# A change to a kernel

A Trainium2 kernel in raw Bass for eight cores. Each change is traced through the code before it is run; then its result is given, and at the end why.

## The inputs

From the reference program:

~~~python
kernel_name = 'mk_macaron_d1_jaxref_1024_85dbb9'
def setup_inputs(seed: int = 0):
    np.random.seed(seed)
    _w = jnp.asarray
    def _L0_attn_setup():
        import jax, jax.numpy as jnp
        import numpy as np
        key = jax.random.key(seed)
        kx, kt = jax.random.split(key)
        b, n, d = (4, 4096, 1024)
        x = jax.random.normal(kx, (b, n, d), dtype=jnp.float32)
        t = jax.random.normal(kt, (n, d), dtype=jnp.float32)
        return {'x': x, 't': t}
    _L0_attn_in = _L0_attn_setup()
    def _L0_ffn_setup():
        import jax, jax.numpy as jnp
        import numpy as np
        DIM = 1024
        HIDDEN = 3072
        SCALE = 1.0 / 127.0
        def _dequant(w_int, dtype):
            return w_int.astype(dtype) * jnp.asarray(SCALE, dtype)
        key = jax.random.key(seed)
        k_x, k_g, k_u, k_d = jax.random.split(key, 4)
        x = jax.random.normal(k_x, (4, 2048, DIM), dtype=jnp.float32)
        w_gate = jax.random.randint(k_g, (HIDDEN, DIM), -127, 128, dtype=jnp.int32)
        w_up = jax.random.randint(k_u, (HIDDEN, DIM), -127, 128, dtype=jnp.int32)
        w_down = jax.random.randint(k_d, (DIM, HIDDEN), -127, 128, dtype=jnp.int32)
        return {'x': x, 'w_gate': w_gate, 'w_up': w_up, 'w_down': w_down}
    _L0_ffn_in = _L0_ffn_setup()
    _d = {
        "L0_attn_x": _L0_attn_in["x"],
        "L0_attn_t": _L0_attn_in["t"],
        "L0_ffn_w_gate": _L0_ffn_in["w_gate"],
        "L0_ffn_w_up": _L0_ffn_in["w_up"],
        "L0_ffn_w_down": _L0_ffn_in["w_down"],
    }
    _x0 = _d["L0_attn_x"]
    _d["L0_attn_x"] = jax.random.normal(jax.random.fold_in(jax.random.key(seed), 1), (8, 8192, 1024), dtype=_x0.dtype)
    del _x0
    return _d
~~~

## The kernel

This version passes the check below.

~~~python
import contextlib
import math
import numpy as np
import ml_dtypes
import concourse.bass as bass
import concourse.mybir as mybir
from concourse.bass_utils import run_bass_kernel_spmd
F32 = mybir.dt.float32
BF16 = mybir.dt.bfloat16
I32 = mybir.dt.int32
AF = mybir.ActivationFunctionType
ALU = mybir.AluOpType
SEQ, DIM, HID, KLEN = 8192, 1024, 3072, 4096
P = 128
SCALE = float(np.float32(1.0 / 127.0))
EPS = 1e-5
MAGIC = 0x5F3759DF
NTILE = SEQ // P
NBLK = NTILE // 4
NCH = DIM // P
NHT = HID // P
NGRP = NCH
NFFT, NS, NR = 12288, 48, 96
S1E = P // 8
S2E = NS // 4
I1E = P // 8
I2E = 16
WCH = 4
def _host_constants():
    p = np.arange(P)
    n1p = 2 * (p & 63) + (p >> 6)
    s = np.arange(NS)
    n = np.arange(P)
    ang = 2 * np.pi * np.outer(p & 63, s + 0.5) / NR
    c_f = np.concatenate([np.cos(ang), -np.sin(ang)], axis=1)
    g = np.exp(-2j * np.pi * (n1p[:, None, None] * (s[None, :, None] + 0.5) / NFFT
                              + n1p[:, None, None] * n[None, None, :] / P))
    c_g = np.stack([g.real, g.imag], axis=2)
    a = 2 * np.pi * np.outer(n, n) / P
    c_w = np.concatenate([np.cos(a), np.sin(a)], axis=1)
    th = 2 * np.pi * (s[:, None, None] + 0.5) * (n[None, :, None] + 128 * np.arange(64)[None, None, :]) / NFFT
    c_h = np.zeros((P, P, 64))
    c_h[0:NS], c_h[NS:NR] = (2.0 / NFFT) * np.cos(th), (-2.0 / NFFT) * np.sin(th)
    return {k: np.ascontiguousarray(v.reshape(P, -1)).astype(ml_dtypes.bfloat16)
            for k, v in (("c_f", c_f), ("c_g", c_g), ("c_w", c_w), ("c_h", c_h))}
class Step:
    def __init__(self, sem):
        self.sem, self.n = sem, 0
    def up(self, ins):
        ins.then_inc(self.sem, 1)
        self.n += 1
class Kernel:
    def __init__(self):
        nc = self.nc = bass.Bass("TRN2", target_bir_lowering=False)
        d = nc.dram_tensor
        self.xw = d("xw", [NTILE, P, DIM], F32, kind="ExternalInput").ap()
        self.tw = d("tw", [NGRP, 2, 32, 64 * P], F32, kind="ExternalInput").ap()
        self.w_h = {k: d("w" + k, [P, NHT * DIM], I32, kind="ExternalInput").ap() for k in "gud"}
        self.c_in = {k: d(k, list(v.shape), BF16, kind="ExternalInput").ap()
                     for k, v in _host_constants().items()}
        self.out_h = d("out", [NTILE, P, DIM], F32, kind="ExternalOutput").ap()
        self.s_w = {k: d("s_w" + k, [P, NHT * DIM], BF16, kind="Internal").ap() for k in "gud"}
        self.s_that = d("s_that", [NGRP, P, 2 * NS * P], BF16, kind="Internal").ap()
        self.s_x1 = d("s_x1", [NGRP, P, 64, P], BF16, kind="Internal").ap()
        self.s_win = d("s_win", [NGRP, P, 64, P], BF16, kind="Internal").ap()
        self.s_x2 = d("s_x2", [NTILE, P, DIM], BF16, kind="Internal").ap()
        self.place()
    def at(self, name, cols, dtype, off):
        size = cols * (2 if dtype == BF16 else 4)
        assert off % 64 == 0 and off >= 17408 and off + size <= 229368, (name, off, size)
        return self.nc.alloc_sbuf_tensor_at(name, [P, cols], dtype, offset=off).ap()
    def place(self):
        self.w = {"g": self.at("wg_sb", NHT * DIM, BF16, 17408),
                  "u": self.at("wu_sb", NHT * DIM, BF16, 66560),
                  "d": self.at("wd_sb", NHT * DIM, BF16, 115712)}
        self.hid = self.at("hid", NHT * 512, BF16, 164864)
        self.xb = [self.at("xb0", 4 * DIM, BF16, 203776), self.at("xb1", 4 * DIM, BF16, 189440)]
        self.lnout = [self.at(f"lnout{i}", DIM, BF16, 197632 + 2048 * i) for i in range(3)]
        self.res = [self.at(f"res{i}", 512, F32, 197632 + 2048 * i) for i in range(3)]
        self.ln = self.at("ln", 4 * DIM, BF16, 211968)
        self.xnT = self.at("xnT", NCH * 512, BF16, 220160)
        self.bst = [self.at("bst0", 4 * 12, F32, 228352), self.at("bst1", 4 * 12, F32, 228544)]
        self.mv = [self.at("mv0", 8, F32, 228736), self.at("mv1", 8, F32, 228800)]
        self.rs = [self.at("rs0", 4, F32, 228864), self.at("rs1", 4, F32, 228928)]
        self.var = [self.at("var0", 4, F32, 228992), self.at("var1", 4, F32, 229056)]
        self.tmp = [self.at("tmp0", 4, F32, 229120), self.at("tmp1", 4, F32, 229184)]
        self.tg = self.at("tg_sb", NS * 2 * P, BF16, 115712)
        self.tf = self.at("tf_sb", NR, BF16, 140288)
        self.twin = self.at("twin", 64 * P, BF16, 140480)
        self.tB = self.at("tB", P * 3 * NS, BF16, 156864)
        self.tX = [self.at(f"tX{i}", 2048, BF16, 193792 + 4096 * i) for i in (0, 1)]
        self.g = self.at("g_sb", NS * 2 * P, BF16, 17408)
        self.f = self.at("f_sb", NR, BF16, 41984)
        self.B = self.at("B", P * 3 * NS, BF16, 42176)
        self.win = self.at("win", 64 * P, BF16, 79040)
        self.T = [self.at(f"T{i}", 2048, BF16, 95424 + 4096 * i) for i in range(3)]
        self.X = [self.at(f"X{i}", 2048, BF16, 107712 + 4096 * i) for i in (0, 1)]
        self.pq = [self.at("pq0", 2048, BF16, 115904), self.at("pq1", 2048, BF16, 120000)]
        self.Z = self.at("Z", P * P, BF16, 124096)
        self.x1 = self.at("x1", 64 * P, BF16, 156864)
        self.yh = self.at("yh", 3 * NS * P + 64 * P, BF16, 173248)
        self.wi = self.at("wi_sb", 2 * P, BF16, 226496)
    def build(self):
        nc = self.nc
        with contextlib.ExitStack() as st:
            self.pair = [st.enter_context(nc.psum_tensor(f"pair{i}", [P, 1024], F32)) for i in range(4)]
            self.pb = [self.pair[i // 2][:, (i % 2) * 512:(i % 2 + 1) * 512] for i in range(8)]
            def sem(name):
                return st.enter_context(nc.semaphore(name))
            self.vs = sem("vec_step")
            self.tc_in, self.t_in = sem("tc_in"), sem("t_in")
            self.t_s1, self.t_s1v, self.t_s1s = sem("t_s1"), sem("t_s1v"), sem("t_s1s")
            self.t_neg, self.c_neg = sem("t_neg"), sem("c_neg")
            self.t_s2, self.t_s2v, self.t_s2s = sem("t_s2"), sem("t_s2v"), sem("t_s2s")
            self.th_out = [sem("th_out0"), sem("th_out1")]
            self.w_in = {k: [sem(f"w{k}_in{q}") for q in range(WCH)] for k in "gud"}
            self.w_back = {k: [sem(f"w{k}_back{q}") for q in range(WCH)] for k in "gud"}
            self.w_dump = sem("w_dump")
            self.fs = {}
            for t in ("f1", "f3"):
                self.fs[t] = {k: sem(t + k) for k in (
                    "x_in0", "x_in1", "ln", "tr", "gate", "up", "silu", "hid", "down", "ev",
                    "o0", "o1", "o2", "x1_out", "l2")}
            self.c_cst, self.c_hw = sem("c_cst"), sem("c_hw")
            self.win_in, self.x1_in, self.x2_out = sem("win_in"), sem("x1_in"), sem("x2_out")
            self.th_in = [sem(f"th_in{i}") for i in range(3)]
            self.c_s1, self.c_b = sem("c_s1"), sem("c_b")
            self.c_s2, self.c_x, self.c_mul = sem("c_s2"), sem("c_x"), sem("c_mul")
            self.c_i1, self.c_zv, self.c_zs = sem("c_i1"), sem("c_zv"), sem("c_zs")
            self.c_i2, self.c_x2 = sem("c_i2"), sem("c_x2")
            with nc.Block() as block:
                block.tensor(self.tensor_program)
                block.vector(self.vector_program)
                block.scalar(self.scalar_program)
                block.gpsimd(self.gpsimd_program)
                block.sync(self.sync_program)
        return nc
    def gpsimd_program(self, g):
        s = self.fs["f1"]
        for grp in range(NGRP):
            if grp:
                g.wait_ge(self.t_s1, S1E * grp)
            for l in (0, 1):
                g.dma_start(out=self.twin[64 * l:64 * l + 32, :], in_=self.tw[grp, l, :, :]).then_inc(self.t_in, 16)
            if grp == 0:
                self.load_x(g, 0)
            if grp < WCH:
                self.cast_weight(g, "g", grp)
                self.cast_weight(g, "u", grp)
        for half in (0, 1):
            g.wait_ge(self.th_out[half], 16 * 3 * NGRP)
        self.load_x(g, 1)
        for q in range(WCH):
            self.cast_weight(g, "d", q)
        for i in range(2, NBLK):
            g.wait_ge(s["x1_out"], 64 * (i - 1))
            g.wait_ge(s["l2"], 4 * (i - 1))
            self.load_x(g, i)
        for grp in range(NGRP):
            if grp == 0:
                g.wait_ge(s["x1_out"], 64 * NBLK)
                g.wait_ge(s["down"], 8 * NBLK)
            else:
                g.wait_ge(self.x2_out, 16 * grp)
            g.dma_start(out=self.x1[:, :], in_=self.s_x1[grp, :, :, :].rearrange("p j c -> p (j c)")
                        ).then_inc(self.x1_in, 16)
            g.wait_ge(self.c_x2, I2E * (grp + 1))
            g.dma_start(out=self.s_x2.rearrange("j p d -> p j d")[:, :, grp * P:(grp + 1) * P],
                        in_=self.x1.rearrange("p (j c) -> p j c", j=64)).then_inc(self.x2_out, 16)
    def load_x(self, g, i):
        g.dma_start(out=self.xb[i % 2].rearrange("p (j c) -> p j c", j=4),
                    in_=self.xw[4 * i:4 * i + 4, :, :].rearrange("j p c -> p j c")
                    ).then_inc(self.fs["f1"]["x_in%d" % (i % 2)], 16)
    def cast_weight(self, g, k, q):
        n = NHT * DIM // WCH
        g.dma_start(out=self.w[k][:, q * n:(q + 1) * n], in_=self.w_h[k][:, q * n:(q + 1) * n]
                    ).then_inc(self.w_in[k][q], 16)
    def sync_program(self, sy):
        sy.dma_start(out=self.tg[:, :], in_=self.c_in["c_g"][:, :]).then_inc(self.tc_in, 16)
        sy.dma_start(out=self.tf[:, :], in_=self.c_in["c_f"][:, :]).then_inc(self.tc_in, 16)
        for grp in range(NGRP):
            for ck in range(6):
                sy.wait_ge(self.t_s2v, 6 * grp + ck + 1)
                sy.wait_ge(self.t_s2s, 6 * grp + ck + 1)
                sy.dma_start(out=self.s_that[grp, :, ck * 2048:(ck + 1) * 2048], in_=self.tX[ck % 2][:, :]
                             ).then_inc(self.th_out[ck % 2], 16)
            if grp == 0:
                self.transposes(sy, "f1", 0)
        self.ffn_sync(sy, "f1")
        self.conv_sync(sy)
        self.ffn_sync(sy, "f3")
        s = self.fs["f3"]
        for slot in range(3):
            sy.wait_ge(s["o%d" % slot], 16 * ((8 * NBLK - slot + 2) // 3))
    def transposes(self, sy, tag, i):
        s = self.fs[tag]
        xt = self.xnT.rearrange("p (c s) -> p c s", c=NCH)
        if i:
            sy.wait_ge(s["up"], NHT * i)
        for k in range(4):
            sy.wait_ge(s["ln"], 4 * i + k + 1)
            sy.dma_start_transpose(xt[:, :, k * P:(k + 1) * P], self.ln[:, k * DIM:(k + 1) * DIM]
                                   ).then_inc(s["tr"], 16)
    def ffn_sync(self, sy, tag):
        s = self.fs[tag]
        f1 = tag == "f1"
        if not f1:
            self.load_x2(sy, 0)
            self.load_x2(sy, 1)
            self.transposes(sy, tag, 0)
        for i in range(NBLK):
            if f1 and i:
                self.store_ln2(sy, i - 1)
            if f1 and i == 1:
                n = NHT * DIM // WCH
                for k in "gud":
                    for q in range(WCH):
                        sy.wait_ge(self.w_in[k][q], 16)
                        sy.dma_start(out=self.s_w[k][:, q * n:(q + 1) * n], in_=self.w[k][:, q * n:(q + 1) * n]
                                     ).then_inc(self.w_dump, 16)
            if i + 1 < NBLK:
                self.transposes(sy, tag, i + 1)
            for k in range(8):
                m = 8 * i + k
                if f1 and k % 2 == 1:
                    j = 4 * i + k // 2
                    sy.wait_ge(s["ev"], m + 1)
                    sy.dma_start(out=self.s_x1.rearrange("g p j c -> p j g c")[:, j, :, :],
                                 in_=self.xb[i % 2][:, (k // 2) * DIM:(k // 2 + 1) * DIM].rearrange(
                                     "p (g c) -> p g c", g=NGRP)).then_inc(s["x1_out"], 16)
                if not f1:
                    sy.wait_ge(s["ev"], m + 1)
                    sy.dma_start(out=self.out_h[4 * i + k // 2, :, (k % 2) * 512:(k % 2 + 1) * 512],
                                 in_=self.res[m % 3][:, :]).then_inc(s["o%d" % (m % 3)], 16)
            if not f1 and i + 2 < NBLK:
                self.load_x2(sy, i + 2)
        if f1:
            self.store_ln2(sy, NBLK - 1)
    def load_x2(self, sy, i):
        sy.dma_start(out=self.xb[i % 2].rearrange("p (j d) -> p j d", j=4),
                     in_=self.s_x2[4 * i:4 * i + 4, :, :].rearrange("j p d -> p j d")).then_inc(self.fs["f3"]["x_in%d" % (i % 2)], 16)
    def store_ln2(self, sy, i):
        s = self.fs["f1"]
        for k in range(4):
            m = 4 * i + k
            sy.wait_ge(s["l2"], m + 1)
            sy.dma_start(out=self.s_win.rearrange("g p j c -> p j g c")[:, m, :, :],
                         in_=self.lnout[m % 3].rearrange("p (g c) -> p g c", g=NGRP)).then_inc(s["o%d" % (m % 3)], 16)
    def conv_sync(self, sy):
        s = self.fs["f1"]
        sy.wait_ge(self.w_dump, 16 * 3 * WCH)
        sy.dma_start(out=self.g[:, :], in_=self.c_in["c_g"][:, :]).then_inc(self.c_cst, 16)
        sy.dma_start(out=self.f[:, :], in_=self.c_in["c_f"][:, :]).then_inc(self.c_cst, 16)
        for slot in range(3):
            sy.wait_ge(s["o%d" % slot], 16 * ((4 * NBLK - slot + 2) // 3))
        self.load_win(sy, 0)
        sy.wait_ge(s["down"], 8 * NBLK)
        sy.wait_ge(s["tr"], 64 * NBLK)
        for ck in range(3):
            self.load_that(sy, 0, ck)
        sy.dma_start(out=self.yh[:, 3 * NS * P:], in_=self.c_in["c_h"][:, :]).then_inc(self.c_hw, 16)
        sy.dma_start(out=self.wi[:, :], in_=self.c_in["c_w"][:, :]).then_inc(self.c_hw, 16)
        sy.wait_ge(self.c_s1, S1E)
        self.load_win(sy, 1)
        for grp in range(NGRP):
            for ck in range(3, 6):
                sy.wait_ge(self.c_mul, 6 * grp + ck - 2)
                self.load_that(sy, grp, ck)
            if grp + 1 < NGRP:
                for ck in range(3):
                    sy.wait_ge(self.c_mul, 6 * grp + ck + 4)
                    self.load_that(sy, grp + 1, ck)
            if grp + 2 < NGRP:
                sy.wait_ge(self.c_s1, S1E * (grp + 2))
                self.load_win(sy, grp + 2)
        n = NHT * DIM // WCH
        sy.wait_ge(self.c_s2, S2E * NGRP)
        for q in range(WCH):
            sy.dma_start(out=self.w["g"][:, q * n:(q + 1) * n], in_=self.s_w["g"][:, q * n:(q + 1) * n]
                         ).then_inc(self.w_back["g"][q], 16)
        sy.wait_ge(self.c_mul, 6 * NGRP)
        for q in range(WCH):
            sy.dma_start(out=self.w["u"][:, q * n:(q + 1) * n], in_=self.s_w["u"][:, q * n:(q + 1) * n]
                         ).then_inc(self.w_back["u"][q], 16)
        sy.wait_ge(self.c_i2, I2E * NGRP)
        sy.wait_ge(self.x2_out, 16 * NGRP)
        for q in range(WCH):
            sy.dma_start(out=self.w["d"][:, q * n:(q + 1) * n], in_=self.s_w["d"][:, q * n:(q + 1) * n]
                         ).then_inc(self.w_back["d"][q], 16)
    def load_win(self, sy, grp):
        sy.dma_start(out=self.win[:, :], in_=self.s_win[grp, :, :, :].rearrange("p j c -> p (j c)")
                     ).then_inc(self.win_in, 16)
    def load_that(self, sy, grp, ck):
        sy.dma_start(out=self.T[ck % 3][:, :], in_=self.s_that[grp, :, ck * 2048:(ck + 1) * 2048]
                     ).then_inc(self.th_in[ck % 3], 16)
    def tensor_program(self, t):
        t.wait_ge(self.tc_in, 32)
        for grp in range(NGRP):
            self.t_group_tensor(t, grp)
        self.ffn_tensor(t, "f1")
        t.wait_ge(self.c_cst, 32)
        self.s1_tensor(t, 0)
        t.wait_ge(self.c_hw, 32)
        for grp in range(NGRP):
            self.s2_tensor(t, grp)
            if grp + 1 < NGRP:
                self.s1_tensor(t, grp + 1)
            self.inverse_tensor(t, grp)
        self.ffn_tensor(t, "f3")
    def t_group_tensor(self, t, grp):
        winv = self.twin.rearrange("p (j c) -> p j c", j=64)
        Bv = self.tB.rearrange("p (a k c) -> p a k c", a=3, c=P)
        gv = self.tg.rearrange("p (s a q) -> p s a q", s=NS, a=2)
        t.wait_ge(self.t_in, 32 * (grp + 1))
        for e in range(S1E):
            pb = self.pair[2 + e % 2]
            u = S1E * grp + e
            if u >= 2:
                t.wait_ge(self.t_s1s if e % 2 == 0 else self.t_s1v, (u - 2) // 2 + 1)
            for c in range(8 * e, 8 * e + 8):
                o = (c % 8 // 4) * 512 + c % 4 * NR
                for l in (0, 1):
                    ins = t.matmul(pb[64 * l:64 * l + 64, o:o + NR], winv[64 * l:64 * l + 32, :, c],
                                   self.tf[64 * l:64 * l + 32, :], start=True, stop=True,
                                   tile_position=(64 * l, 64 * l))
            ins.then_inc(self.t_s1, 1)
        for e in range(S2E):
            u = S2E * grp + e
            if e in (0, 3):
                t.wait_ge(self.t_neg, 2 * grp + (1 if e == 0 else 2))
            if u >= 2:
                t.wait_ge(self.t_s2s if e % 2 == 0 else self.t_s2v, (u - 2) // 2 + 1)
            self.s2_matmuls(t, self.pair[e % 2], gv, Bv, e).then_inc(self.t_s2, 1)
    def s2_matmuls(self, t, pb, gv, Bv, e):
        for sq in range(4):
            k = 4 * e + sq
            o = pb[:, 256 * sq:256 * sq + 256]
            t.matmul(o, gv[:, k, 0, :], Bv[:, 1:3, k, :], start=True, stop=False)
            ins = t.matmul(o, gv[:, k, 1, :], Bv[:, 0:2, k, :], start=False, stop=True)
        return ins
    def ffn_tensor(self, t, tag):
        s = self.fs[tag]
        f1 = tag == "f1"
        w_in = self.w_in if f1 else self.w_back
        wg = self.w["g"].rearrange("p (h c q) -> p h c q", h=NHT, c=NCH)
        wu = self.w["u"].rearrange("p (h c q) -> p h c q", h=NHT, c=NCH)
        wd = self.w["d"].rearrange("p (h d) -> p h d", h=NHT)
        xt = self.xnT.rearrange("p (c s) -> p c s", c=NCH)
        hid = self.hid.rearrange("p (h s) -> p h s", h=NHT)
        pg, pu, pd = self.pb[0:2], self.pb[2:4], self.pb[4:8]
        if f1:
            t.wait_ge(self.t_s1s, S1E // 2 * NGRP)
            t.wait_ge(self.t_s1v, S1E // 2 * NGRP)
            t.wait_ge(self.t_s2s, S2E // 2 * NGRP)
            t.wait_ge(self.t_s2v, S2E // 2 * NGRP)
        else:
            t.wait_ge(self.c_zs, I1E // 2 * NGRP)
            t.wait_ge(self.c_zv, I1E // 2 * NGRP)
            t.wait_ge(self.c_x2, I2E * NGRP)
        for i in range(NBLK):
            t.wait_ge(s["tr"], 64 * (i + 1))
            for ht in range(NHT):
                n = i * NHT + ht
                q = ht % 2
                if i == 0 and ht % 6 == 0:
                    t.wait_ge(w_in["g"][ht // 6], 16)
                if n >= 2:
                    t.wait_ge(s["silu"], n - 1)
                for c in range(NCH):
                    ins = t.matmul(pg[q][:, :], wg[:, ht, c, :], xt[:, c, :], start=(c == 0), stop=(c == NCH - 1))
                ins.then_inc(s["gate"], 1)
                if i == 0 and ht % 6 == 0:
                    t.wait_ge(w_in["u"][ht // 6], 16)
                if n >= 2:
                    t.wait_ge(s["hid"], n - 1)
                for c in range(NCH):
                    ins = t.matmul(pu[q][:, :], wu[:, ht, c, :], xt[:, c, :], start=(c == 0), stop=(c == NCH - 1))
                ins.then_inc(s["up"], 1)
            for k in range(8):
                m = 8 * i + k
                tt, dh = k // 2, k % 2
                if m >= 4:
                    t.wait_ge(s["ev"], m - 3)
                for hc in range(NHT):
                    if i == 0 and k == 0 and hc % 6 == 0:
                        t.wait_ge(w_in["d"][hc // 6], 16)
                    if k == 0 and hc == NHT - 2:
                        t.wait_ge(s["hid"], NHT * (i + 1))
                    ins = t.matmul(pd[k % 4][:, :], hid[:, hc, tt * P:(tt + 1) * P],
                                   wd[:, hc, dh * 512:(dh + 1) * 512], start=(hc == 0), stop=(hc == NHT - 1))
                ins.then_inc(s["down"], 1)
    def s1_tensor(self, t, grp):
        winv = self.win.rearrange("p (j c) -> p j c", j=64)
        t.wait_ge(self.win_in, 16 * (grp + 1))
        if grp == 0:
            t.wait_ge(self.fs["f1"]["ev"], 8 * NBLK)
        if grp >= 2:
            t.wait_ge(self.c_x2, I2E * (grp - 1))
        for e in range(S1E):
            pb = self.pair[2 + e % 2]
            if e >= 2:
                t.wait_ge(self.c_b, S1E * grp + e - 1)
            for c in range(8 * e, 8 * e + 8):
                o = (c % 8 // 4) * 512 + c % 4 * NR
                for l in (0, 1):
                    ins = t.matmul(pb[64 * l:64 * l + 64, o:o + NR], winv[64 * l:64 * l + 64, :, c],
                                   self.f[64 * l:64 * l + 64, :], start=True, stop=True,
                                   tile_position=(64 * l, 64 * l))
            ins.then_inc(self.c_s1, 1)
    def s2_tensor(self, t, grp):
        Bv = self.B.rearrange("p (a k c) -> p a k c", a=3, c=P)
        gv = self.g.rearrange("p (s a q) -> p s a q", s=NS, a=2)
        for e in range(S2E):
            if e in (0, 3):
                t.wait_ge(self.c_neg, 2 * grp + (1 if e == 0 else 2))
            if e >= 2:
                t.wait_ge(self.c_x, S2E * grp + e - 1)
            self.s2_matmuls(t, self.pair[e % 2], gv, Bv, e).then_inc(self.c_s2, 1)
    def inverse_tensor(self, t, grp):
        hv = self.yh[0:NR, 3 * NS * P:].rearrange("p (n q) -> p n q", n=P)
        zv = self.Z.rearrange("p (n c) -> p n c", c=P)
        t.wait_ge(self.c_mul, 6 * (grp + 1))
        for e in range(I1E):
            pb = self.pair[e % 2]
            if e >= 2:
                t.wait_ge(self.c_zs if e % 2 == 0 else self.c_zv, I1E // 2 * grp + (e - 2) // 2 + 1)
            for cq in range(8):
                c = 8 * e + cq
                o = pb[:, cq * P:(cq + 1) * P]
                t.matmul(o, self.yh[:, 3 * NS * c + NS:3 * NS * c + NS + P], self.wi[:, 0:P], start=True, stop=False)
                ins = t.matmul(o, self.yh[:, 3 * NS * c:3 * NS * c + P], self.wi[:, P:2 * P], start=False, stop=True)
            ins.then_inc(self.c_i1, 1)
        t.wait_ge(self.c_zs, I1E // 2 * (grp + 1))
        t.wait_ge(self.c_zv, I1E // 2 * (grp + 1))
        if grp + 1 < NGRP:
            t.wait_ge(self.c_b, S1E * (grp + 2))
        else:
            t.wait_ge(self.c_x2, I2E * grp)
        for e in range(I2E):
            pb = self.pb[4 + e % 4]
            if e >= 4:
                t.wait_ge(self.c_x2, I2E * grp + e - 3)
            for jq in range(4):
                for l in (0, 1):
                    n1 = 2 * (4 * e + jq) + l
                    ins = t.matmul(pb[64 * l:64 * l + 64, jq * P:(jq + 1) * P], hv[:, n1, :], zv[0:NR, n1, :],
                                   start=True, stop=True, tile_position=(0, 64 * l))
            ins.then_inc(self.c_i2, 1)
    def vector_program(self, v):
        st = Step(self.vs)
        for grp in range(NGRP):
            for e in range(1, S1E, 2):
                v.wait_ge(self.t_s1, S1E * grp + e + 1)
                self.s1_copy(v.tensor_copy, self.tB, e).then_inc(self.t_s1v, 1)
            v.wait_ge(self.t_s1v, S1E // 2 * (grp + 1))
            v.wait_ge(self.t_s1s, S1E // 2 * (grp + 1))
            self.negate(v, self.tB, self.t_neg)
            for e in range(1, S2E, 2):
                ck = e // 2
                u = 3 * grp + ck // 2
                v.wait_ge(self.t_s2, S2E * grp + e + 1)
                if u:
                    v.wait_ge(self.th_out[ck % 2], 16 * u)
                self.s2_copy(v.tensor_copy, self.tX[ck % 2], e).then_inc(self.t_s2v, 1)
            if grp == 0:
                self.first_norm(v, "f1", st)
        self.ffn_vector(v, "f1", st)
        for grp in range(NGRP):
            self.conv_vector(v, grp, st)
        v.wait_ge(self.x2_out, 16 * NGRP)
        self.first_norm(v, "f3", st)
        self.ffn_vector(v, "f3", st)
    def s1_copy(self, copy, B, e):
        return copy(B[:, NS * P:].rearrange("p (k b c) -> p k b c", k=NR, c=4)[:, :, 2 * e:2 * e + 2, :],
                    self.pair[2 + e % 2].rearrange("p (b w) -> p b w", b=2)[:, :, 0:4 * NR].rearrange(
                        "p b (c k) -> p k b c", c=4))
    def negate(self, v, B, sem):
        for a, b in ((0, 12 * P), (12 * P, NS * P)):
            v.tensor_scalar(B[:, a:b], B[:, 2 * NS * P + a:2 * NS * P + b], -1.0, None, ALU.mult).then_inc(sem, 1)
    def i1_copy(self, copy, e):
        return copy(self.Z[0:NR, :].rearrange("p (n c) -> p n c", c=P)[:, :, 8 * e:8 * e + 8],
                    self.pair[e % 2][0:NR, :].rearrange("p (c n) -> p n c", c=8))
    def s2_copy(self, copy, X, e):
        return copy(X.rearrange("p (c r s) -> p c r s", c=P, r=2)[:, :, :, 4 * (e % 2):4 * (e % 2) + 4],
                    self.pair[e % 2].rearrange("p (s r c) -> p c r s", s=4, r=2))
    def tile_stats(self, v, st, x, which, k):
        b = self.bst[which][:, 12 * k:12 * k + 12]
        st.up(v.bn_stats(b[:, 0:6], x[:, k * DIM:k * DIM + 512]))
        st.up(v.bn_stats(b[:, 6:12], x[:, k * DIM + 512:(k + 1) * DIM]))
        v.wait_ge(self.vs, st.n)
        st.up(v.bn_aggr(self.mv[which][:, 2 * k:2 * k + 2], b))
    def rsqrt(self, v, st, which):
        mv = self.mv[which].rearrange("p (k two) -> p k two", two=2)
        vv, y, tmp = self.var[which], self.rs[which], self.tmp[which]
        v.wait_ge(self.vs, st.n)
        st.up(v.tensor_scalar(vv[:, :], mv[:, :, 1], 1.0, EPS, ALU.mult, ALU.add))
        v.wait_ge(self.vs, st.n)
        st.up(v.tensor_single_scalar(y.bitcast(I32), vv.bitcast(I32), 1, ALU.logical_shift_right))
        v.wait_ge(self.vs, st.n)
        st.up(v.tensor_scalar(y.bitcast(I32), y.bitcast(I32), -1, MAGIC, ALU.mult, ALU.add))
        for _ in range(3):
            v.wait_ge(self.vs, st.n)
            st.up(v.tensor_mul(tmp, y, y))
            v.wait_ge(self.vs, st.n)
            st.up(v.scalar_tensor_tensor(tmp, tmp, -0.5, vv, ALU.mult, ALU.mult))
            v.wait_ge(self.vs, st.n)
            st.up(v.scalar_tensor_tensor(y, tmp, 1.5, y, ALU.add, ALU.mult))
        v.wait_ge(self.vs, st.n)
    def apply(self, v, out, x, which, k):
        return v.tensor_scalar(out, x[:, k * DIM:(k + 1) * DIM], self.mv[which][:, 2 * k:2 * k + 1],
                               self.rs[which][:, k:k + 1], ALU.subtract, ALU.mult)
    def first_norm(self, v, tag, st):
        s = self.fs[tag]
        v.wait_ge(s["x_in0"], 16)
        for k in range(4):
            self.tile_stats(v, st, self.xb[0], 0, k)
        self.rsqrt(v, st, 0)
        for k in range(4):
            self.apply(v, self.ln[:, k * DIM:(k + 1) * DIM], self.xb[0], 0, k).then_inc(s["ln"], 1)
    def ffn_vector(self, v, tag, st):
        s = self.fs[tag]
        f1 = tag == "f1"
        def ln2(i, k):
            m = 4 * i + k
            if m >= 3:
                v.wait_ge(s["o%d" % (m % 3)], 16 * (m // 3))
            self.apply(v, self.lnout[m % 3][:, :], self.xb[i % 2], 1, k).then_inc(s["l2"], 1)
        for i in range(NBLK):
            xn = self.xb[(i + 1) % 2]
            for ht in range(NHT):
                n = i * NHT + ht
                h = self.hid[:, ht * 512:(ht + 1) * 512]
                v.wait_ge(s["silu"], n + 1)
                v.wait_ge(s["up"], n + 1)
                v.tensor_mul(h, h, self.pb[2 + ht % 2][:, :]).then_inc(s["hid"], 1)
                if f1 and i and ht == 0:
                    self.rsqrt(v, st, 1)
                if f1 and i and 1 <= ht <= 4:
                    ln2(i - 1, ht - 1)
                if i + 1 < NBLK:
                    if ht == 14:
                        v.wait_ge(s["x_in%d" % ((i + 1) % 2)], 16 * ((i + 1) // 2 + 1))
                    if 14 <= ht <= 17:
                        self.tile_stats(v, st, xn, 0, ht - 14)
                    if ht == 18:
                        self.rsqrt(v, st, 0)
                        v.wait_ge(s["tr"], 64 * (i + 1))
                    if 19 <= ht <= 22:
                        k = ht - 19
                        self.apply(v, self.ln[:, k * DIM:(k + 1) * DIM], xn, 0, k).then_inc(s["ln"], 1)
            x = self.xb[i % 2]
            for k in range(8):
                m = 8 * i + k
                xh = x[:, k * 512:(k + 1) * 512]
                v.wait_ge(s["down"], m + 1)
                if f1:
                    v.scalar_tensor_tensor(xh, self.pb[4 + k % 4][:, :], 0.5 * SCALE * SCALE, xh,
                                           ALU.mult, ALU.add).then_inc(s["ev"], 1)
                    if k % 2 == 1:
                        v.wait_ge(s["ev"], m + 1)
                        self.tile_stats(v, st, x, 1, k // 2)
                else:
                    if m >= 3:
                        v.wait_ge(s["o%d" % (m % 3)], 16 * (m // 3))
                    v.scalar_tensor_tensor(self.res[m % 3][:, :], self.pb[4 + k % 4][:, :], 0.5 * SCALE * SCALE, xh,
                                           ALU.mult, ALU.add).then_inc(s["ev"], 1)
        if f1:
            self.rsqrt(v, st, 1)
            for k in range(4):
                ln2(NBLK - 1, k)
    def conv_vector(self, v, grp, st):
        if grp == 0:
            v.wait_ge(self.fs["f1"]["x1_out"], 64 * NBLK)
            v.wait_ge(self.fs["f1"]["down"], 8 * NBLK)
            for slot in range(3):
                v.wait_ge(self.fs["f1"]["o%d" % slot], 16 * ((4 * NBLK - slot + 2) // 3))
            v.wait_ge(self.c_b, S1E)
            self.negate(v, self.B, self.c_neg)
        else:
            v.wait_ge(self.c_i1, I1E * grp)
        Pt, Qt = (t.rearrange("p (c r s) -> p c r s", c=P, r=2) for t in self.pq)
        yv = self.yh[:, 0:3 * NS * P].rearrange("p (c a s) -> p c a s", c=P, a=3)
        for ck in range(6):
            n = 6 * grp + ck
            sl = slice(8 * ck, 8 * ck + 8)
            X = self.X[ck % 2].rearrange("p (c r s) -> p c r s", c=P, r=2)
            T = self.T[ck % 3].rearrange("p (c r s) -> p c r s", c=P, r=2)
            v.wait_ge(self.c_x, S2E * grp + 2 * (ck + 1))
            v.wait_ge(self.th_in[ck % 3], 16 * (2 * grp + ck // 3 + 1))
            if n:
                v.wait_ge(self.c_mul, n)
            v.tensor_mul(self.pq[0][:, :], self.X[ck % 2][:, :], self.T[ck % 3][:, :])
            v.tensor_mul(Qt[:, :, 0, :], X[:, :, 0, :], T[:, :, 1, :])
            st.up(v.tensor_mul(Qt[:, :, 1, :], X[:, :, 1, :], T[:, :, 0, :]))
            v.wait_ge(self.vs, st.n)
            v.tensor_sub(yv[:, :, 1, sl], Pt[:, :, 0, :], Pt[:, :, 1, :])
            st.up(v.tensor_add(yv[:, :, 2, sl], Qt[:, :, 0, :], Qt[:, :, 1, :]))
            v.wait_ge(self.vs, st.n)
            v.tensor_scalar(yv[:, :, 0, sl], yv[:, :, 2, sl], -1.0, None, ALU.mult).then_inc(self.c_mul, 1)
        if grp + 1 < NGRP:
            v.wait_ge(self.c_b, S1E * (grp + 2))
            self.negate(v, self.B, self.c_neg)
        for e in range(1, I1E, 2):
            v.wait_ge(self.c_i1, I1E * grp + e + 1)
            self.i1_copy(v.tensor_copy, e).then_inc(self.c_zv, 1)
        v.wait_ge(self.x1_in, 16 * (grp + 1))
        for e in range(I2E):
            v.wait_ge(self.c_i2, I2E * grp + e + 1)
            xs = self.x1[:, e * 512:(e + 1) * 512]
            v.tensor_add(xs, xs, self.pb[4 + e % 4][:, :]).then_inc(self.c_x2, 1)
    def scalar_program(self, s):
        for grp in range(NGRP):
            for e in range(0, S1E, 2):
                s.wait_ge(self.t_s1, S1E * grp + e + 1)
                self.s1_copy(s.copy, self.tB, e).then_inc(self.t_s1s, 1)
            for e in range(0, S2E, 2):
                ck = e // 2
                u = 3 * grp + ck // 2
                s.wait_ge(self.t_s2, S2E * grp + e + 1)
                if u:
                    s.wait_ge(self.th_out[ck % 2], 16 * u)
                self.s2_copy(s.copy, self.tX[ck % 2], e).then_inc(self.t_s2s, 1)
        for half in (0, 1):
            s.wait_ge(self.th_out[half], 16 * 3 * NGRP)
        self.ffn_scalar(s, "f1")
        self.s1_scalar(s, 0)
        for grp in range(NGRP):
            self.conv_scalar(s, grp)
        s.wait_ge(self.x2_out, 16 * NGRP)
        self.ffn_scalar(s, "f3")
    def ffn_scalar(self, sc, tag):
        s = self.fs[tag]
        for n in range(NBLK * NHT):
            ht = n % NHT
            sc.wait_ge(s["gate"], n + 1)
            sc.activation(self.hid[:, ht * 512:(ht + 1) * 512], self.pb[ht % 2][:, :], AF.Silu, scale=SCALE
                          ).then_inc(s["silu"], 1)
    def s1_scalar(self, s, grp):
        if grp == 0:
            s.wait_ge(self.w_dump, 16 * 3 * WCH)
        for e in range(S1E):
            s.wait_ge(self.c_s1, S1E * grp + e + 1)
            self.s1_copy(s.copy, self.B, e).then_inc(self.c_b, 1)
    def conv_scalar(self, s, grp):
        for e in range(S2E):
            ck = e // 2
            n = 6 * grp + ck
            s.wait_ge(self.c_s2, S2E * grp + e + 1)
            if n >= 2:
                s.wait_ge(self.c_mul, n - 1)
            self.s2_copy(s.copy, self.X[ck % 2], e).then_inc(self.c_x, 1)
        if grp + 1 < NGRP:
            self.s1_scalar(s, grp + 1)
        for e in range(0, I1E, 2):
            s.wait_ge(self.c_i1, I1E * grp + e + 1)
            self.i1_copy(s.copy, e).then_inc(self.c_zs, 1)
_NC = {}
def kernel(L0_attn_x, L0_attn_t, L0_ffn_w_gate, L0_ffn_w_up, L0_ffn_w_down):
    x = np.asarray(L0_attn_x)
    if "nc" not in _NC:
        _NC["nc"] = Kernel().build()
    def tokens(a, n2):
        return a.reshape(n2, 64, 2, DIM).transpose(1, 2, 0, 3)
    t = tokens(np.asarray(L0_attn_t, dtype=np.float32), 32)
    t = t.reshape(64, 2, 32, NGRP, P).transpose(3, 1, 2, 0, 4)
    wt = [np.asarray(w, dtype=np.int32).reshape(NHT, P, NCH, P).transpose(3, 0, 2, 1)
          for w in (L0_ffn_w_gate, L0_ffn_w_up)]
    wd = np.asarray(L0_ffn_w_down, dtype=np.int32).reshape(DIM, NHT, P).transpose(2, 1, 0)
    base = {"tw": np.ascontiguousarray(t.reshape(NGRP, 2, 32, 64 * P)),
            "wg": np.ascontiguousarray(wt[0].reshape(P, -1)),
            "wu": np.ascontiguousarray(wt[1].reshape(P, -1)),
            "wd": np.ascontiguousarray(wd.reshape(P, -1))}
    base.update(_host_constants())
    in_maps = []
    for c in range(8):
        m = dict(base)
        m["xw"] = np.ascontiguousarray(tokens(x[c].astype(np.float32), 64).reshape(NTILE, P, DIM))
        in_maps.append(m)
    res = run_bass_kernel_spmd(_NC["nc"], in_maps, core_ids=list(range(8)))
    outs = []
    for c in range(8):
        o = res.results[c]["out"].reshape(64, 2, 64, DIM)
        outs.append(o.transpose(2, 0, 1, 3).reshape(SEQ, DIM))
    return np.stack(outs, axis=0).astype(np.float32)
~~~

## The check

Each version is built for the chip and then run in the instruction-level simulator with its race detector on. The run must end, and the outputs must be finite and agree with the reference within bounds. A version can fail by a data race, a semaphore race, a deadlock, NaN or inf, wrong values, a read of memory that it has not written, or a refusal by the build. The simulator fills memory that was never written with NaN and refuses most reads of bytes that still belong to an earlier tile.

## Change 1, to the kernel above

~~~diff
--- before.py
+++ after.py
@@ -122,7 +122,8 @@
                     "x_in0", "x_in1", "ln", "tr", "gate", "up", "silu", "hid", "down", "ev",
                     "o0", "o1", "o2", "x1_out", "l2")}
             self.c_cst, self.c_hw = sem("c_cst"), sem("c_hw")
-            self.win_in, self.x1_in, self.x2_out = sem("win_in"), sem("x1_in"), sem("x2_out")
+            self.win_in, self.x1_in = sem("win_in"), sem("x1_in")
+            self.x2_out = [sem(f"x2_out{q}") for q in range(4)]
             self.th_in = [sem(f"th_in{i}") for i in range(3)]
             self.c_s1, self.c_b = sem("c_s1"), sem("c_b")
             self.c_s2, self.c_x, self.c_mul = sem("c_s2"), sem("c_x"), sem("c_mul")
@@ -161,12 +162,15 @@
                 g.wait_ge(s["x1_out"], 64 * NBLK)
                 g.wait_ge(s["down"], 8 * NBLK)
             else:
-                g.wait_ge(self.x2_out, 16 * grp)
+                for q in range(4):
+                    g.wait_ge(self.x2_out[q], 16 * grp)
             g.dma_start(out=self.x1[:, :], in_=self.s_x1[grp, :, :, :].rearrange("p j c -> p (j c)")
                         ).then_inc(self.x1_in, 16)
-            g.wait_ge(self.c_x2, I2E * (grp + 1))
-            g.dma_start(out=self.s_x2.rearrange("j p d -> p j d")[:, :, grp * P:(grp + 1) * P],
-                        in_=self.x1.rearrange("p (j c) -> p j c", j=64)).then_inc(self.x2_out, 16)
+            for q in range(4):
+                g.wait_ge(self.c_x2, I2E * grp + 4 * (q + 1))
+                g.dma_start(out=self.s_x2.rearrange("j p d -> p j d")[:, 16 * q:16 * q + 16, grp * P:(grp + 1) * P],
+                            in_=self.x1[:, 16 * q * P:16 * (q + 1) * P].rearrange("p (j c) -> p j c", j=16)
+                            ).then_inc(self.x2_out[q], 16)
     def load_x(self, g, i):
         g.dma_start(out=self.xb[i % 2].rearrange("p (j c) -> p j c", j=4),
                     in_=self.xw[4 * i:4 * i + 4, :, :].rearrange("j p c -> p j c")
@@ -205,9 +209,14 @@
         s = self.fs[tag]
         f1 = tag == "f1"
         if not f1:
+            sy.wait_ge(self.c_i2, I2E * NGRP)
             self.load_x2(sy, 0)
+            self.transposes(sy, tag, 0)
+            n = NHT * DIM // WCH
+            for q in range(WCH):
+                sy.dma_start(out=self.w["d"][:, q * n:(q + 1) * n], in_=self.s_w["d"][:, q * n:(q + 1) * n]
+                             ).then_inc(self.w_back["d"][q], 16)
             self.load_x2(sy, 1)
-            self.transposes(sy, tag, 0)
         for i in range(NBLK):
             if f1 and i:
                 self.store_ln2(sy, i - 1)
@@ -237,6 +246,7 @@
         if f1:
             self.store_ln2(sy, NBLK - 1)
     def load_x2(self, sy, i):
+        sy.wait_ge(self.x2_out[i // 4], 16 * NGRP)
         sy.dma_start(out=self.xb[i % 2].rearrange("p (j d) -> p j d", j=4),
                      in_=self.s_x2[4 * i:4 * i + 4, :, :].rearrange("j p d -> p j d")).then_inc(self.fs["f3"]["x_in%d" % (i % 2)], 16)
     def store_ln2(self, sy, i):
@@ -282,11 +292,6 @@
         for q in range(WCH):
             sy.dma_start(out=self.w["u"][:, q * n:(q + 1) * n], in_=self.s_w["u"][:, q * n:(q + 1) * n]
                          ).then_inc(self.w_back["u"][q], 16)
-        sy.wait_ge(self.c_i2, I2E * NGRP)
-        sy.wait_ge(self.x2_out, 16 * NGRP)
-        for q in range(WCH):
-            sy.dma_start(out=self.w["d"][:, q * n:(q + 1) * n], in_=self.s_w["d"][:, q * n:(q + 1) * n]
-                         ).then_inc(self.w_back["d"][q], 16)
     def load_win(self, sy, grp):
         sy.dma_start(out=self.win[:, :], in_=self.s_win[grp, :, :, :].rearrange("p j c -> p (j c)")
                      ).then_inc(self.win_in, 16)
@@ -467,7 +472,6 @@
         self.ffn_vector(v, "f1", st)
         for grp in range(NGRP):
             self.conv_vector(v, grp, st)
-        v.wait_ge(self.x2_out, 16 * NGRP)
         self.first_norm(v, "f3", st)
         self.ffn_vector(v, "f3", st)
     def s1_copy(self, copy, B, e):
@@ -626,7 +630,8 @@
         self.s1_scalar(s, 0)
         for grp in range(NGRP):
             self.conv_scalar(s, grp)
-        s.wait_ge(self.x2_out, 16 * NGRP)
+        for q in range(4):
+            s.wait_ge(self.x2_out[q], 16 * NGRP)
         self.ffn_scalar(s, "f3")
     def ffn_scalar(self, sc, tag):
         s = self.fs[tag]
~~~

### Trace

1. The hunks, in order.
   - `build`: `x2_out` becomes a list of four semaphores.
   - `gpsimd_program`: the single `x1`→`s_x2` store per group becomes four quarter stores. Each waits on `c_x2` and increments `x2_out[q]`. The next `x1` load waits on all four.
   - `ffn_sync` (f3): adds a `c_i2` wait. The order is now `load_x2(0)`, `transposes(0)`, the `w["d"]` reload from `s_w`, `load_x2(1)`.
   - `load_x2`: adds a wait on `x2_out[i // 4]`.
   - `conv_sync`: drops the `w["d"]` reload and, with it, the waits on `c_i2` and `x2_out`.
   - `vector_program`: drops the `x2_out` wait before `first_norm`.
   - `scalar_program`: waits on all four `x2_out`.

2. Semaphore supply. Three are added to roughly ninety, and the Trainium skill's overview gives 256 per core. This closes. All printed uses of `x2_out` now index the list.

3. Quarter geometry. Vector iteration e writes `x1[:, e*512:(e+1)*512]`, which is four j. Quarter q spans columns 2048q to 2048q+2047, that is e = 4q to 4q+3.
   - Group 0, q=0 waits for `c_x2` at 4; q=3 waits for 16.
   - Group 7, q=1 waits for 112+8 = 120; q=3 waits for 128.
   - Each count says that the last add of its quarter has finished, so the stores read finished data.
   - The shapes agree: destination `[p, 16, 128]`, source `[p, 16, 128]`, both bf16, from GpSimd and so plain SWDGE.

4. Could two DMAs in flight share one `x2_out[q]`? The store for grp+1 follows a GpSimd wait for 16*(grp+1) on every quarter, so each semaphore has one DMA outstanding at a time. The `x1` reload for grp+1 is behind the same waits, so it cannot overwrite bytes that a store still reads. Closed.

5. `load_x2` indices: i = 0..3 use quarter 0 and read tiles 0..15; i = 4 uses quarter 1 with tiles 16..19; i = 15 uses quarter 3 with tiles 60..63. Each wait is for 128, which means all eight groups have stored that quarter. The DRAM read is therefore of landed data.

6. Does `load_x2(0)` overwrite live `yh`? `xb0` occupies 203776..211968, and `yh` runs 173248..226496. The last readers of `yh` are the `inverse_tensor` matmuls, whose second phase increments `c_i2` to 128. The added `sy.wait_ge(self.c_i2, I2E * NGRP)` stands before the load. The `yh` writes by VectorE come before those matmuls through `c_mul`. `xb1` (189440..197632) is loaded later on the same SP stream, so the same wait covers it.

7. Does VectorE need the removed wait? `first_norm` writes `ln` (211968..220160), inside old `yh`, after `x_in0` reaches 16. That increment comes from `load_x2(0)`, issued after `c_i2` = 128, so the matmul reads have finished. `mv`, `rs` and `bst` start at 228352, past `wi` at 226496..227008. The transposes write `xnT` at 220160..228352, over `yh` and `wi`, and both were last read before the final `c_i2`. Closed.

8. ScalarE writes `hid`, 164864..189440, which overlaps the end of `x1` (156864..173248). Its loop over four `x2_out[q]` waits for 128 each comes before `ffn_scalar`. VectorE touches `hid` only after `silu`, so it is covered through ScalarE.

9. Now the reload of `w["d"]`: 115712 + 24*1024*2 = 164864. The four chunks are 12288 bytes each, so chunk q=3 is 152576..164864. `x1` starts at 156864; its quarter 0 is 156864..160960 and its quarter 1 is 160960..165056. Chunk 3 therefore overwrites all of quarter 0 and bytes 160960..164864 of quarter 1.

10. Which waits precede that chunk on SP? In `ffn_sync` (f3), in order: `c_i2` ≥ 128, `x2_out[0]` ≥ 128 inside `load_x2(0)`, and `ln` 1..4 inside `transposes`. The quarter 0 store is covered. Is the group 7 store of quarter 1, which increments `x2_out[1]`, covered by any of them?
    - `c_i2` is incremented by TensorE and says nothing of a DMA.
    - `ln` comes from VectorE, which finished its `x1` adds but no longer waits on any `x2_out`. Its chain goes back to `x_in0`, hence to `x2_out[0]` only.
    - The two stores are both issued by GpSimd, quarter 1 after quarter 0. The Trainium skill's DMA page states that completion is not FIFO per issuing engine; in any case a completed quarter 0 says nothing about a later quarter 1.
    - ScalarE's waits on `x2_out[1]` are on its own stream. SP reads no ScalarE semaphore before this reload; `up` is skipped for i = 0.
    So no path orders the quarter 1 read before the chunk 3 write.

11. Were those bytes ordered before? The removed `conv_sync` lines waited for the whole-store `x2_out` at 16*8 before the `w["d"]` reload. That wait went with the block, and only `x2_out[0]` takes its place.

12. The other overlaps of the reload with buffers of the conv phase are with `Z` (124096..156864), `pq` and the last 192 bytes of `X1`. `Z` was last read before `c_i2` 128; `pq` and `X` are past the `c_mul` 48 wait in `conv_sync`. These close.

13. Progress: SP waits for `ln`, VectorE for `x_in0`, which SP issued earlier; GpSimd waits only for VectorE. `ffn_tensor` waits for `tr` and `w_back["d"]`, both reachable. No cycle.

14. Weighing. Values probably come out right on a typical schedule, since the quarter 1 store has the time of a load, a norm and transposes to finish. The accesses to 160960..164864 of SBUF are nevertheless unordered: a DMA read by the last quarter 1 store and a DMA write by chunk 3 of `w["d"]`. With the race detector on, a data race is the forecast. No earlier fault was found.

Verdict before the run: it fails with a data race (chance of passing: 7 in 100).

### Result

The version failed with a data race.

~~~text
RaceCondition: Single-core race (core 0)
WRITE(wd_sb_45) without proper synchronization with prior op READ(x1_85) that updates x2_out1 to 128, but this WRITE only waited on x2_out1 >= 112. Both are SDMA packets (numbered per (queue, engine) ring, over the whole run, in the order their producers registered them): prior is packets on SWDGE queue 0 (qPoolDynamic) engines 0,1,2,3,4,5,6,7,8,9,10,11,12,13,14,15 (#81 on engine 0); current is packets on HWDGE queue of SP (qSPDynamicHW) engines 0,1,2,3,4,5,6,7,8,9,10,11,12,13,14,15 (#330 on engine 0): different DMA queues, and nothing but a waited semaphore orders packets across queues. Remed [cut]
Prior Instruction I-39018 :  PL DMACopy out=[dt.bfloat16@s_x2_set+2098048:[[1024, 128], [131072, 16], [1, 128]]] in=[dt.bfloat16@x1_85_set+2048:[[8192, 128], [128, 16], [1, 128]]] queue=qPoolDynamic mode=Copy oob_is_err=True cce_op=AluOpType.bypass single_packet=False ant_dge_precooked=False  update:S[x2_out1]+=16
Current Instruction I-39736 :  SP DMACopy out=[dt.bfloat16@wd_sb_45_set+18432:[[24576, 128], [1, 6144]]] in=[dt.bfloat16@s_wd_set+18432:[[24576, 128], [1, 6144]]] queue=qSPDynamicHW mode=Copy oob_is_err=True cce_op=AluOpType.bypass single_packet=False ant_dge_precooked=True  update:S[wd_back3]+=16
~~~

## Trying a fix

Step 10 found it: the prior read at `x1_85_set+2048` is the group 7 store of quarter 1, raising `x2_out1` to 128; the write at `wd_sb_45_set+18432` is chunk 3, with only 112 inherited. SP needs the 128 before this reload.

~~~diff
--- before.py
+++ after.py
@@ -213,4 +213,5 @@
             self.load_x2(sy, 0)
             self.transposes(sy, tag, 0)
+            sy.wait_ge(self.x2_out[1], 16 * NGRP)
             n = NHT * DIM // WCH
             for q in range(WCH):
~~~

The wait for 128 puts the last quarter 1 read before chunk 3; quarter 0 is already covered by `load_x2(0)`, and quarters 2 and 3 start at 165056, past the end of `wd_sb` at 164864. All eight increments come from GpSimd stores that need only VectorE's adds, so no cycle arises. ScalarE keeps its four waits before `hid`. What remains is a fault that the first race hid in the reordered f3 start, and none was found there. Chance of passing: 93 in 100.

The patched version passed the check.

The run confirms that one wait for `x2_out[1]` at 128 removes the race; a chip run was not made. It cures the fault, but holds chunks 0 to 2 as well, which end at 152576, below `x1`: that overlap with the quarter 1 store is given up. The forecast's "need only VectorE's adds" is false: GpSimd also waits for `x1_out`, `down` and its own earlier stores, and no cycle follows.

## Why change 1 failed

A waited completion semaphore orders one DMA's write after another DMA's read on a different queue, and queue order does not; the message says so, and the Trainium skill's DMA page says the same of dependent DMAs. Before the change, `sy.wait_ge(self.x2_out, 16 * NGRP)` stood ahead of this reload and covered the whole store. A chip could be harmed too: a late store would write weight bytes into `s_x2`. How often that happens is not run.

The trace in hindsight. The forecast was right, and by the reported cause. Steps 9 and 10 decided it; their byte ranges recount correctly.

Some side claims are false. Step 10, "SP reads no ScalarE semaphore before this reload": `sync_program` has `sy.wait_ge(self.t_s2s, ...)`, which ScalarE raises. It precedes ScalarE's `x2_out` waits, so it gives no order here.

Step 13, "GpSimd waits only for VectorE": GpSimd also waits for `s["down"]`, raised by TensorE, and for `x1_out` and `x2_out[q]`, raised by DMAs. No cycle follows.

Step 10 also claims that `c_i2` "says nothing of a DMA" and that the chain of `ln` goes back "to `x2_out[0]` only". Both final counts follow VectorE's group 7 `x1_in` wait, and that load was issued after GpSimd had waited for every `x2_out[q]` at 112. They therefore carry `x2_out[1]` to 112, still short of what the reload needs.

The result settles the ordering doubt of step 10, and the patched version's pass shows no second fault behind it. How often values would go wrong, step 14's doubt, is not run.

To carry over. When one completion semaphore is split by piece and a wait on the whole is removed, list by byte range every later write over the old source buffer and every later access of the destination. Check that each is ordered after every piece it overlaps, for instance by its own engine's wait or by a semaphore that is raised only after another engine's wait for that piece.
